# A change to a kernel

A Trainium2 kernel in Tile for eight cores. Each change is traced through the code before it is run; then its result is given, and at the end why.

## The inputs

From the reference program:

~~~python
kernel_name = 'mk_prb_d2_jaxref_r4_4eaf77'
~~~

The reference program's inputs, by name, type and shape, before any split over the cores:

~~~text
L0_attn_x: bfloat16 [8, 512, 256]
L0_attn_W_qkv: bfloat16 [256, 768]
L0_attn_b_qkv: bfloat16 [768]
L0_ffn_centroids: bfloat16 [8, 256]
L0_ffn_ln_g: bfloat16 [8, 256]
L0_ffn_ln_b: bfloat16 [8, 256]
L0_ffn_w1: bfloat16 [8, 1024, 256]
L0_ffn_b1: bfloat16 [8, 1024]
L0_ffn_w2: bfloat16 [8, 256, 1024]
L0_ffn_b2: bfloat16 [8, 256]
L1_attn_Wqkv_w: bfloat16 [768, 256]
L1_attn_Wqkv_b: bfloat16 [768]
L1_attn_conv_w: bfloat16 [256, 256, 3]
L1_attn_conv_b: bfloat16 [256]
L1_attn_out_w: bfloat16 [256, 256]
L1_attn_out_b: bfloat16 [256]
L1_ffn_U1: bfloat16 [256, 64]
L1_ffn_V1: bfloat16 [64, 1024]
L1_ffn_b1: bfloat16 [1024]
L1_ffn_U2: bfloat16 [1024, 64]
L1_ffn_V2: bfloat16 [64, 256]
L1_ffn_b2: bfloat16 [256]
~~~

## The kernel

This version passes the check below. Parts that the changes do not touch are left out, as marked.

~~~python
import struct
from concourse import mybir
import concourse.bass as bass
F32 = mybir.dt.float32
BF = mybir.dt.bfloat16
I32 = mybir.dt.int32
U32 = mybir.dt.uint32
F16 = mybir.dt.float16
AF = mybir.ActivationFunctionType
ALU = mybir.AluOpType
AX = mybir.AxisListType
NEG = -1e30
SHIFT0 = 30.0
CAP = 112
ALL8 = [list(range(8))]
# ... lines 16 to 21 left out
def fill(eng, ap, bits):
    return eng.memset(ap.bitcast(F32), struct.unpack("<f", struct.pack("<HH", bits, bits))[0])
# ... lines 24 to 26 left out
class Plan:
    LAT, TICK, BUSY, FAST, SLOW, SWITCH = 0.24, 3.413, 3060, 0.512e-3, 0.833e-3, 128
    def __init__(self, bufs):
        self.free = dict(P=0.0, V=0.0, A=0.0, G=0.0)
        self.slots = [0.0] * bufs
# ... lines 32 to 37 left out
        self.order = []
    def add(self, name, fn, deps=(), after=(), pe=(), post=(), pool=0, prio=0, lat=0.0, par=None):
        if pe and not isinstance(pe, (list, tuple)):
            pe = [(pe, 1.0, "f")]
        self.items.append((name, fn, tuple(deps), tuple(after), pe, tuple(post), pool, prio, lat, par))
    def start(self, it):
        name, fn, deps, after, pe, post, pool, prio, lat, par = it
        t = 0.0
        for d in deps:
# ... lines 47 to 49 left out
        if pe or not post:
            if par is not None and self.last[0] is not None and self.last[0] != par and pe[0][2] == "r":
                return max(t, self.last[1])
            return max(t, self.free["P"] + (0.0 if not pe or pe[0][2] == self.kind else 0.1))
        return t
    def run(self):
        while self.items:
            best = []
            for i, it in enumerate(self.items):
                if all(d in self.done for d in it[2]) and all(d in self.done for d in it[3]):
                    par = it[9]
                    beside = par is not None and self.last[0] is not None and self.last[0] != par
# ... lines 62 to 65 left out
            name, fn, deps, after, pe, post, pool, prio, lat, par = self.items.pop(i)
            fn()
            self.order.append((name, fn))
            if post and not pe:
                t = max(t, self.free[post[0][0]])
            if pe:
# ... lines 72 to 78 left out
                t = max(t + 0.02, self.free["P"])
                self.free["P"] = t
# ... lines 81 to 87 left out
def kernel(tc, ins, outs):
    nc = tc.nc
    PE, V, A, G = nc.tensor, nc.vector, nc.scalar, nc.gpsimd
# ... lines 91 to 93 left out
    order = tc.manual_schedule(engines={mybir.EngineType.PE, mybir.EngineType.DVE, mybir.EngineType.Activation, mybir.EngineType.Pool})
    order.__enter__()
    def nosync(later, earlier):
        tc.add_manual_dep(
            later.ins, earlier.ins.name,
            mybir.DependencyInfo(mybir.DependencyClass.NoSync, mybir.DependencyReason.DATA),
            reason="order")
    with tc.sbuf_pool(name="cst", bufs=1) as cp, \
# ... lines 102 to 115 left out
        fill(V, rows[:], 0)
# ... lines 117 to 150 left out
        v1 = cp.tile([64, 1024], BF, name="v1")
        nc.sync.dma_start(out=v1[:], in_=ins["L1_ffn_V1"][:, :])
# ... lines 153 to 161 left out
        fill(V, ones[:], B_ONE)
# ... lines 163 to 168 left out
        G.affine_select(out=ident[:], in_=ones[:], pattern=[[1, 128]], compare_op=ALU.is_equal, fill=0.0, base=0, channel_multiplier=-1)
        fill(V, wp0[:, :, :, 16:32], 0)
        fill(V, v32[:, :, :, 16:32], B_ONE)
        desc = cp.tile([128, 4, 8], F32, name="desc")
        G.iota(desc[:], pattern=[[0, 4], [-1, 8]], base=8, channel_multiplier=0, allow_small_or_imprecise_dtypes=True)
        eoff = cp.tile([1, 4, 8], BF, name="eoff")
        G.iota(eoff[:], pattern=[[0, 4], [CAP, 8]], base=0, channel_multiplier=0, allow_small_or_imprecise_dtypes=True)
        earlier = cp.tile([128, 128], BF, name="earlier")
        G.affine_select(out=earlier[:], in_=ones[:], pattern=[[1, 128]], compare_op=ALU.is_gt, fill=0.0, base=0, channel_multiplier=-1)
        slots = cp.tile([128, 8 * CAP], F16, name="slots")
        G.iota(slots[:], pattern=[[1, 8 * CAP]], base=0, channel_multiplier=0, allow_small_or_imprecise_dtypes=True)
        xT = wk.tile([128, 2, 512], BF, name="xT")
        vec = cp.tile([128, NR], F32, name="vec")
        st = wk.tile([128, 4, 6], F32, name="st")
# ... lines 183 to 185 left out
        for hb in range(2):
# ... lines 187 to 196 left out
            for t in (2 * hb, 2 * hb + 1):
                V.bn_stats(out=st[:, t, :], in_=x[:, t, :])
        for t in range(4):
            V.bn_aggr(out=mv[:, t, :], in_=st[:, t, :])
        ve = wk.tile([128, 4], F32, name="ve")
        V.tensor_scalar(out=ve[:], in0=mv[:, :, 1], scalar1=EPS, scalar2=None, op0=ALU.add)
        ve2 = wk.tile([128, 4], F32, name="ve2")
        V.tensor_scalar(out=ve2[:], in0=mv[:, :, 1], scalar1=1.0 + EPS, scalar2=EPS * EPS, op0=ALU.mult, op1=ALU.add)
        rstd = wk.tile([128, 4], F32, name="rstd")
        G.tensor_tensor(out=rstd[:], in0=ve[:], in1=mhalf[:], op=ALU.pow)
        s2 = wk.tile([128, 4], F32, name="s2")
        glast_const = G.tensor_tensor(out=s2[:], in0=ve2[:], in1=mhalf[:], op=ALU.pow)
        for k in range(2):
            G.tensor_copy(wp0[:, k, :, 0:16], w0[:, k, 0:512].rearrange("p (h d) -> p h d", d=16))
# ... lines 211 to 220 left out
        V.tensor_tensor(out=muc[:], in0=bcast(mv[:, :, 0], 8), in1=csum[:].unsqueeze(1).to_broadcast([128, 4, 8]), op=ALU.mult)
        V.tensor_tensor(out=aff[:], in0=pr[:], in1=muc[:], op=ALU.subtract)
        mx = wk.tile([128, 4], F32, name="mx")
        V.tensor_reduce(out=mx[:], in_=aff[:], axis=AX.X, op=ALU.max)
        eq = wk.tile([128, 4, 8], F32, name="eq")
        V.tensor_tensor(out=eq[:], in0=aff[:], in1=bcast(mx[:], 8), op=ALU.is_equal)
        xn = wk.tile([128, 4, 256], BF, name="xn")
        nmr = wk.tile([128, 4], F32, name="nmr")
        V.scalar_tensor_tensor(out=nmr[:], in0=mv[:, :, 0], scalar=-1.0, in1=rstd[:], op0=ALU.mult, op1=ALU.mult)
        for t in range(2):
            A.activation(out=xn[:, t, :], in_=x[:, t, :], func=AF.Identity, bias=nmr[:, t:t + 1], scale=rstd[:, t:t + 1])
        V.tensor_tensor(out=eq[:], in0=eq[:], in1=desc[:], op=ALU.mult)
        cm = wk.tile([128, 4], F32, name="cm")
        V.tensor_reduce(out=cm[:], in_=eq[:], axis=AX.X, op=ALU.max)
        oh = wk.tile([128, 4, 8], BF, name="oh")
        V.tensor_tensor(out=oh[:], in0=desc[:], in1=bcast(cm[:], 8), op=ALU.is_equal)
# ... lines 237 to 253 left out
        V.tensor_scalar(out=hn[:, 0, :], in0=x[:, 0, :], scalar1=mv[:, 0, 0:1], scalar2=s2[:, 0:1], op0=ALU.subtract, op1=ALU.mult)
        pos = wk.tile([128, 4, 8], F32, name="pos")
        V.tensor_tensor(out=pos[:], in0=pc[:], in1=oh[:], op=ALU.mult)
        ixs = wk.tile([128, 4], F32, name="ixs")
        V.tensor_reduce(out=ixs[:], in_=pos[:], axis=AX.X, op=ALU.add)
        S = wk.tile([128, 4, 8, CAP], BF, tag="b1", name="S")
        for t in range(4):
            V.tensor_scalar(out=S[:, t].rearrange("p e c -> p (e c)"), in0=slots[:], scalar1=ixs[:, t:t + 1], scalar2=None, op0=ALU.is_equal)
# ... lines 262 to 265 left out
        A.copy(vec[:], tpv[:])
        qkT = wk.tile([128, 2, 4, 512], BF, tag="b3", name="qkT0")
        qT, kT = qkT[:, 0], qkT[:, 1]
        def proj0(g, ek=V, eq_=A):
            for dst, off, bias, eng in ((kT, 512, R_K0, ek), (qT, 0, R_Q0, eq_)):
# ... lines 271 to 273 left out
                if eng is A:
                    A.activation(out=dst[:, g, :], in_=p[:], func=AF.Identity, bias=vec[:, bias + g:bias + g + 1], scale=1.0)
                else:
                    V.tensor_scalar(out=dst[:, g, :], in0=p[:], scalar1=vec[:, bias + g:bias + g + 1], scalar2=None, op0=ALU.add)
# ... lines 278 to 290 left out
        for k in range(2):
            for eh in range(2):
                p = ps_m.tile([128, 4, CAP], F32, tag="m", name="pd")
                for t in range(4):
                    PE.matmul(p[:], lhsT=hn[:, t, k * 128:(k + 1) * 128], rhs=S[:, t, eh * 4:eh * 4 + 4, :], start=(t == 0), stop=(t == 3))
# ... lines 296 to 299 left out
        with tc.collective(replica_groups=ALL8, shared_outs=[recv[:]], sems=1) as cc:
            inc = cc.remote_dma_broadcast_einops(
                recv.rearrange("p r k c -> p r (k c)"), disp.rearrange("p s k c -> p s (k c)"),
                remote_sem=cc.sems[0], rearrange="R P S F -> S P R F")
            cc.wait_inc(cc.sems[0], inc, acquire=[recv[:]])
        zl = wk.tile([128, 4], F32, name="zl")
        V.tensor_tensor(out=zl[:], in0=mx[:], in1=rstd[:], op=ALU.mult)
        alpha = wk.tile([128, 4], F32, name="alpha")
        A.activation(out=alpha[:], in_=zl[:], func=AF.Tanh, bias=0.0, scale=0.5)
        V.tensor_scalar(out=alpha[:], in0=alpha[:], scalar1=0.5, scalar2=0.5, op0=ALU.mult, op1=ALU.add)
        ixm = wk.tile([128, 4], F32, name="ixm")
        V.tensor_scalar(out=ixm[:], in0=ixs[:], scalar1=float(8 * CAP - 1), scalar2=None, op0=ALU.min)
# ... lines 312 to 315 left out
        w2T = wk.tile([128, 8, 256], BF, name="w2T")
        rx = wk.tile([128, 4, 256], F32, name="rx")
        G.tensor_tensor(out=rx[:], in0=x[:], in1=xn[:], op=ALU.add)
# ... lines 319 to 323 left out
        fill(G, wp1[:, :, :, 16:32], 0)
        cwp = cp.tile([128, 3, 2, 16, 32], BF, name="cwp")
        cwpf = cwp.rearrange("p a k h e -> p a k (h e)")
        fill(G, cwp[:, :, :, :, 16:32], 0)
        v4 = cp.tile([128, 4, 8, 2, 32], BF, name="v4")
        fill(G, v4[:], 0)
        negT = cp.tile([128, 2, 128], BF, name="negT")
        fill(G, negT[:], 0)
        G.affine_select(out=negT[:], in_=negT[:], pattern=[[0, 2], [1, 128]], compare_op=ALU.is_ge, fill=NEG, base=0, channel_multiplier=-1)
        negN = cp.tile([128, 512], BF, name="negN")
        fill(G, negN[:], 0)
        G.affine_select(out=negN[:, 384:512], in_=negN[:, 384:512], pattern=[[-1, 128]], compare_op=ALU.is_ge, fill=NEG, base=0, channel_multiplier=1)
        nident = cp.tile([128, 128], BF, name="nident")
        G.tensor_scalar(out=nident[:], in0=ident[:], scalar1=-1.0, scalar2=None, op0=ALU.mult)
# ... lines 338 to 340 left out
        fill(G, mpb[:], 0)
        hot = cp.tile([128, 4, 32], BF, name="hot")
        G.memset(hot[:], 1.0)
        G.affine_select(out=hot[:], in_=hot[:], pattern=[[1, 4], [-1, 32]], compare_op=ALU.is_equal, fill=0.0, base=0, channel_multiplier=0)
        G.memset(hot[:, 0, 4:32], 1.0)
        spread = cp.tile([128, 2, 4, 2, 16], BF, name="spread")
        idq = ident.rearrange("p (c s) -> p c s", s=32)
        for o in range(2):
            for c in range(0, 4, 2):
                G.tensor_copy(spread[:, o, c:c + 2], idq[:, c ^ 2:(c ^ 2) + 2, 2 * o:2 * o + 2].unsqueeze(3).to_broadcast([128, 2, 2, 16]))
        ctx1 = wk.tile([128, 2, 514], BF, name="ctx1")
        G.memset(ctx1[:, :, 0:1], 0.0)
        G.memset(ctx1[:, :, 513:514], 0.0)
        kz1 = wk.tile([128, 16, 512], BF, name="kz1")
        fill(G, kz1[:], 0)
        obs = cp.tile([128, 256], F32, name="obs")
        G.tensor_tensor(out=obs[:], in0=ob[:], in1=fb2[:], op=ALU.add)
        x1 = wk.tile([128, 4, 256], F32, name="x1")
        rd0 = wk.tile([128, 4, 16], F32, name="rd0")
        rh = wk.tile([128, 2, 8, CAP], BF, name="rh")
        hT = wk.tile([128, 8, 8, CAP], BF, tag="b2", name="hT")
        ysend = wk.tile([CAP, 8, 256], BF, name="ysend")
        yret = nc.dram_tensor("yret", [8 * CAP, 256], BF, kind="Internal")
        yg = [wk.tile([128, 256], BF, name=f"yg{t}") for t in range(4)]
        plan = Plan(6)
        Ps0, o0 = {}, {}
        n0c, fc = [0], [0.0]
        def score0(g, kt, pi):
            n0c[0] += 1
            ss = [ps_m.tile([128, 512], F32, tag="m", name="s0") for _ in range(2)]
            for i, hh in enumerate(PAIRS[pi]):
                PE.matmul(ss[i][:], lhsT=kT[32 * hh:32 * hh + 32, g, kt * 128:(kt + 1) * 128],
                          rhs=qT[32 * hh:32 * hh + 32, g, :], start=True, stop=True)
            P = pp.tile([128, 2, 512], BF, tag="P", bufs=8, name="P0")
            for i in range(2):
                A.activation(out=P[:, i, :], in_=ss[i][:], func=AF.Exp, bias=0.0, scale=1.0)
            Ps0[g, kt, pi] = P
        def value0(g, kt):
            if kt == 0:
                o0[g] = ps_o.tile([128, 512], F32, tag="o", name="o0")
            for hh in range(4):
                PE.matmul(o0[g][32 * hh:32 * hh + 32, :], lhsT=v32[:, kt, 4 * g + hh, :], rhs=Ps0[g, kt, hh % 2][:, hh // 2, :],
                          start=(kt == 0), stop=(kt == 3), skip_group_check=True)
        def norm0(g):
            T = pp.tile([128, 16, 32], F32, tag="T0", bufs=2, name="T0")
            V.transpose(out=T[:], in_=o0[g][:].rearrange("p (j m) -> p m j", m=16))
            V.reciprocal(out=rd0[:, g, :], in_=T[:, :, 16])
# ... lines 388 to 399 stand in the diff
            for q in (0, 1):
                plan.add(("proj0", g, q), lambda g=g, q=q: proj0_one(g, q), pe=1024, post=[("V", 0.6)], pool=1, prio=4)
        prev = None
        for g in range(4):
            for kt in range(4):
                for pi in range(2):
                    plan.add(("s0", g, kt, pi), lambda g=g, kt=kt, pi=pi: score0(g, kt, pi),
                             deps=[("proj0", g, q) for q in (0, 1)] if g >= 2 else [], after=([prev] if prev else []) + ([("v0", (4 * g + kt - 3) // 4, (kt - 3) % 4)] if 4 * g + kt >= 3 else []),
                             pe=[(512, 0.5, "r")], post=[("A", 0.93)], pool=2, prio=lambda: 8 if n0c[0] * 16.0 < 20 * fc[0] + 16 else 3, par=pi)
                    prev = ("s0", g, kt, pi)
                plan.add(("v0", g, kt), lambda g=g, kt=kt: value0(g, kt),
                         deps=[("s0", g, kt, 0), ("s0", g, kt, 1), ("projv", kt)] + ([("n0", g - 2)] if g >= 2 else []),
                         after=[("v0", g, kt - 1)] if kt else ([("v0", g - 1, 3)] if g else []), pe=[(512, 1.0, "c")], prio=8.5)
            plan.add(("n0", g), lambda g=g: norm0(g), deps=[("v0", g, 3)], post=[("V", 1.3), ("G", 0.5)], prio=5)
        def ew1(k):
            tp = ps_m.tile([128, 8, 128], BF, tag="m", name="tw1")
            for f in range(8):
                PE.transpose(tp[:, f, :], w1n[:, f, k * 128:(k + 1) * 128], ident[:])
            V.tensor_copy(w1T[:, k, :], tp[:].rearrange("p f c -> p (f c)"))
        def ew2(h):
            tp = ps_m.tile([128, 4, 2, 128], BF, tag="m", name="tw2")
            for f in range(4):
                for k in range(2):
                    PE.transpose(tp[:, f, k, :], w2n[:, k, (4 * h + f) * 128:(4 * h + f + 1) * 128], ident[:])
            V.tensor_copy(w2T[:, 4 * h:4 * h + 4, :], tp[:].rearrange("p f k c -> p f (k c)"))
        def scale_recv():
            for k in range(2):
                V.tensor_scalar(out=rh[:, k], in0=recv[:, :, k, :], scalar1=vec[:, R_LG + k:R_LG + k + 1], scalar2=vec[:, R_LB + k:R_LB + k + 1], op0=ALU.mult, op1=ALU.add)
        def ffn1(ch, f):
            fc[0] += 0.5
            p = ps_m.tile([128, 4, CAP], F32, tag="m", name="pf1")
            for k in range(2):
                PE.matmul(p[:], lhsT=w1T[:, k, f * 128:(f + 1) * 128], rhs=rh[:, k, ch * 4:ch * 4 + 4, :], start=(k == 0), stop=(k == 1))
            V.tensor_scalar(out=hT[:, f, ch * 4:ch * 4 + 4, :], in0=p[:], scalar1=vec[:, R_B1 + f:R_B1 + f + 1], scalar2=0.0, op0=ALU.add, op1=ALU.max)
        def ffn2(r):
            fc[0] += 1.0
            p = ps_m.tile([CAP, 256], F32, tag="m", name="pf2")
            for f in range(8):
                PE.matmul(p[:], lhsT=hT[:, f, r, :], rhs=w2T[:, f, :], start=(f == 0), stop=(f == 7))
            V.tensor_tensor(out=ysend[:, r, :], in0=p[:], in1=b2e[0:CAP, :], op=ALU.add)
        def send_back():
            yret3 = yret[:, :].rearrange("(r p) d -> p r d", p=CAP)
            with tc.collective(replica_groups=ALL8, shared_outs=[yret3], sems=1) as cc:
                inc = cc.remote_dma_broadcast_einops(
                    yret3, ysend[:], remote_sem=cc.sems[0], rearrange="R P S F -> S P R F")
                cc.wait_inc(cc.sems[0], inc, acquire=[yret3])
        def gather(t):
            G.indirect_dma_start(out=yg[t][:], out_offset=None, in_=yret[:, :], in_offset=bass.IndirectOffsetOnAxis(ap=ixi[t][:], axis=0))
# ... lines 448 to 452 left out
        plan.add("rh", scale_recv, deps=["recv"], post=[("V", 1.2)], prio=7)
        for ch in range(2):
            for f in range(8):
                plan.add(("f1", ch, f), lambda ch=ch, f=f: ffn1(ch, f), deps=["rh", ("ew1", 0), ("ew1", 1)], pe=896, post=[("V", 0.55)], pool=1, prio=7)
            for r in range(4 * ch, 4 * ch + 4):
                plan.add(("f2", r), lambda r=r: ffn2(r), deps=[("f1", ch, f) for f in range(8)] + [("ew2", 0), ("ew2", 1)], pe=2048, post=[("V", 0.35)], pool=1, prio=7)
        plan.add("ret", send_back, deps=[("f2", r) for r in range(8)], post=[("G", 3.0)], prio=8)
        for t in range(4):
            plan.add(("yg", t), lambda t=t: gather(t), deps=["ret"], after=[("yg", t - 1)] if t else [], post=[("G", 1.0)], lat=2.2, prio=8)
# ... lines 462 to 492 left out
        xn1 = wk.tile([128, 4, 256], BF, name="xn1")
        xn1T = wk.tile([128, 2, 512], BF, name="xn1T")
        def l1_stats(t):
            V.scalar_tensor_tensor(out=x1[:, t, :], in0=yg[t][:], scalar=alpha[:, t:t + 1], in1=rx[:, t, :], op0=ALU.mult, op1=ALU.add)
            V.bn_stats(out=st1[:, t, :], in_=x1[:, t, :])
            V.bn_aggr(out=mv1[:, t, :], in_=st1[:, t, :])
        def l1_rstd(hb):
            a, b = 2 * hb, 2 * hb + 2
            V.tensor_scalar(out=ve1[:, a:b], in0=mv1[:, a:b, 1], scalar1=EPS, scalar2=None, op0=ALU.add)
            G.tensor_tensor(out=rs1[:, a:b], in0=ve1[:, a:b], in1=mhalf[:, a:b], op=ALU.pow)
            if hb:
                V.scalar_tensor_tensor(out=nm1[:, a:b], in0=mv1[:, a:b, 0], scalar=-1.0, in1=rs1[:, a:b], op0=ALU.mult, op1=ALU.mult)
        def l1_norm(t):
            if t < 2:
                V.tensor_scalar(out=xn1[:, t, :], in0=x1[:, t, :], scalar1=mv1[:, t, 0:1], scalar2=rs1[:, t:t + 1], op0=ALU.subtract, op1=ALU.mult)
            else:
                A.activation(out=xn1[:, t, :], in_=x1[:, t, :], func=AF.Identity, bias=nm1[:, t:t + 1], scale=rs1[:, t:t + 1])
        def l1_bias(t):
            G.tensor_tensor(out=x1[:, t, :], in0=x1[:, t, :], in1=obs[:], op=ALU.add)
        def l1_trans(hb):
            tp = ps_m.tile([128, 2, 256], BF, tag="m", name="tp1")
            for i in range(2):
                for k in range(2):
                    PE.transpose(tp[:, k, i * 128:(i + 1) * 128], xn1[:, 2 * hb + i, k * 128:(k + 1) * 128], ident[:])
            (V.tensor_copy if hb == 0 else A.copy)(xn1T[:, :, hb * 256:(hb + 1) * 256], tp[:])
        def l1_qk(hb, g):
            hs = slice(hb * 256, (hb + 1) * 256)
            p = ps_m.tile([128, 2, 256], F32, tag="m", name="pqk1")
            for i, off in ((0, 512), (1, 0)):
                for k in range(2):
                    PE.matmul(p[:, i, :], lhsT=wp1f[:, k, off + g * 128:off + (g + 1) * 128], rhs=xn1T[:, k, hs], start=(k == 0), stop=(k == 1))
            V.tensor_scalar(out=k1T[:, g, hs], in0=p[:, 0, :], scalar1=vec[:, R_K1 + g:R_K1 + g + 1], scalar2=None, op0=ALU.add)
            A.activation(out=q1T[:, g, hs], in_=p[:, 1, :], func=AF.Identity, bias=vec[:, R_Q1 + g:R_Q1 + g + 1], scale=1.0)
        def l1_keyz(hb, g):
            hs = slice(hb * 256, (hb + 1) * 256)
            for hh in range(4):
                G.tensor_copy(kz1[32 * hh:32 * hh + 32, 4 * g + hh, hs], k1T[32 * hh:32 * hh + 32, g, hs])
        def l1_v(t):
            p = ps_m.tile([128, 256], F32, tag="m", name="pv1")
            for k in range(2):
                PE.matmul(p[:], lhsT=xn1T[:, k, t * 128:(t + 1) * 128], rhs=wt1[:, k, :], start=(k == 0), stop=False)
            PE.matmul(p[:], lhsT=ones[0:1, :], rhs=bv1[0:1, :], start=False, stop=True)
            for b in range(2):
                A.copy(v4[:, t, :, b, b * 16:b * 16 + 16], p[:].rearrange("p (c b d) -> p c b d", b=2, d=16)[:, :, b, :])
        for t in range(4):
            plan.add(("x1", t), lambda t=t: l1_stats(t), deps=[("yg", t), ("n0", t)], post=[("V", 1.0)], prio=9)
        for hb in range(2):
            ts = (2 * hb, 2 * hb + 1)
            plan.add(("rs", hb), lambda hb=hb: l1_rstd(hb), deps=[("x1", t) for t in ts], post=[("V", 0.1), ("G", 0.6), ("V", 0.07)], prio=9)
            for t in ts:
                plan.add(("xn1", t), lambda t=t: l1_norm(t), deps=[("rs", hb)], post=[("A", 0.5) if hb else ("V", 0.33)], prio=9)
                plan.add(("x1b", t), lambda t=t: l1_bias(t), deps=[("xn1", t)], post=[("G", 0.5)], prio=-1)
            plan.add(("xT1", hb), lambda hb=hb: l1_trans(hb), deps=[("xn1", t) for t in ts], pe=480, post=[("A", 0.48) if hb else ("V", 0.4)], pool=1, prio=9)
            for g in range(4):
                plan.add(("qk1", hb, g), lambda hb=hb, g=g: l1_qk(hb, g), deps=[("xT1", hb), ("tq1", 0), ("tq1", 1)], pe=1024, post=[("V", 0.39), ("A", 0.37)], pool=1, prio=(5.5, 4, 2.5, 2.5)[g] if hb else 9 - g)
# ... lines 548 to 554 stand in the diff
            V.scalar_tensor_tensor(out=ok[:], in0=rd0[:], scalar=1e25, in1=ok[:], op0=ALU.is_le, op1=ALU.mult)
            rank = cp.tile([128, 4], F32, name="rank")
            V.scalar_tensor_tensor(out=rank[:], in0=cm[:], scalar=float(CAP), in1=ixs[:], op0=ALU.mult, op1=ALU.add)
            V.tensor_scalar(out=rank[:], in0=rank[:], scalar1=9.0 * CAP - 0.5, scalar2=None, op0=ALU.is_le)
            V.tensor_tensor(out=ok[:], in0=ok[:], in1=bcast(rank[:], 16), op=ALU.mult)
            okm = cp.tile([128, 1], F32, name="okm")
            V.tensor_reduce(out=okm[:], in_=ok.rearrange("p t h -> p (t h)"), axis=AX.X, op=ALU.min)
            okb = cp.tile([128, 1], BF, name="okb")
# ... lines 563 to 576 stand in the diff
                for h8 in range(8):
                    h = 8 * hh8 + h8
# ... lines 579 to 585 stand in the diff
                        tp = ps_m.tile([128, 4, 128], BF, tag="m", name="tps")
                        for kt in range(4):
                            PE.transpose(tp[:, kt, :], P[:, 0, kt * 128:(kt + 1) * 128], ident[:])
                        V.tensor_copy(P[:, 1, :], tp[:].rearrange("p k q -> p (k q)"))
                        o = ps_m.tile([128, 32], F32, tag="m", name="os")
                        for kt in range(4):
                            PE.matmul(o[:], lhsT=P[:, 1, kt * 128:(kt + 1) * 128], rhs=v32[:, kt, h, :], start=(kt == 0), stop=(kt == 3))
                        V.reciprocal(out=sm[:, 1:2], in_=o[:, 16:17])
                        V.tensor_scalar(out=O[:, h8, t, :], in0=o[:, 0:16], scalar1=sm[:, 1:2], scalar2=None, op0=ALU.mult)
                nc.sync.dma_start(out=av[:, 8 * hh8:8 * hh8 + 8], in_=O[:])
            nc.sync.dma_start(out=x1[:], in_=attd[:, :].rearrange("(t p) d -> p t d", p=128))
            V.tensor_tensor(out=rx[:], in0=x[:], in1=xn[:], op=ALU.add)
            V.tensor_tensor(out=rx[:], in0=rx[:], in1=x1[:], op=ALU.add)
            for t in range(4):
                tp = ps_m.tile([128, 2, 128], BF, tag="m", name="tph")
                for k in range(2):
                    PE.transpose(tp[:, k, :], hn[:, t, k * 128:(k + 1) * 128], ident[:])
                V.tensor_copy(xT[:, :, t * 128:(t + 1) * 128], tp[:])
                V.memset(yg[t][:], 0.0)
            V.tensor_copy(ohf32[:], oh[:])
            for e in range(8):
                nc.sync.dma_start(out=w1n[:], in_=ins["L0_ffn_w1"][e].rearrange("(t p) d -> p t d", p=128))
                nc.sync.dma_start(out=w2n[:], in_=ins["L0_ffn_w2"][e].rearrange("(t p) f -> p t f", p=128))
                nc.sync.dma_start(out=b2e[:], in_=ins["L0_ffn_b2"][e].partition_broadcast(128))
                with nc.allow_non_contiguous_dma(reason="vectors of one expert"):
                    nc.sync.dma_start(out=evb[:, 0:2], in_=ins["L0_ffn_ln_g"][e].rearrange("(k p) -> p k", p=128))
                    nc.sync.dma_start(out=evb[:, 2:4], in_=ins["L0_ffn_ln_b"][e].rearrange("(k p) -> p k", p=128))
                    nc.sync.dma_start(out=evb[:, 4:12], in_=ins["L0_ffn_b1"][e].rearrange("(k p) -> p k", p=128))
                V.tensor_copy(evf[:], evb[:])
                for k in range(2):
                    ew1(k)
                    ew2(k)
                    V.tensor_scalar(out=xnT[:, k, :], in0=xT[:, k, :], scalar1=evf[:, k:k + 1], scalar2=evf[:, 2 + k:3 + k], op0=ALU.mult, op1=ALU.add)
                for f in range(8):
# ... lines 620 to 650 stand in the diff
                    segs.append((t, 128 * t, 128 * (t + 1)) if len(ts) > 1 else (t, 0, 128 * (t + 1)))
                ahead[0] += ts != (0,)
                sn = [ps_m.tile([128, 512], F32, tag="m", name="sn") for _ in range(2)]
                for t, c0, n in segs:
                    for i, hh in enumerate(PAIRS[pi]):
                        PE.matmul(sn[i][:, c0:c0 + n], lhsT=qsrc[32 * hh:32 * hh + 32, g, t * 128:(t + 1) * 128],
                                  rhs=k1T[32 * hh:32 * hh + 32, g, 0:n], start=True, stop=True, skip_group_check=True)
                for i, hh in enumerate(PAIRS[pi]):
                    for t, c0, n in segs:
                        V.tensor_tensor_reduce(out=junk[nR[0] % 4][:, 0:n], in0=sn[i][:, c0:c0 + n], in1=negN[:, 512 - n:512], scale=1.0, scalar=-3e38,
                                               op0=ALU.add, op1=ALU.max, accum_out=mpad[:, which, t % 2, g, hh:hh + 1])
                        nR[0] += 1
            def M(g):
                V.tensor_copy(mpb[:, which, :, g, 16::32], mpad[:, which, :, g, :])
            def Q(qb, g):
                p = ps_m.tile([128, 256], F32, tag="m", name="pqa")
                PE.matmul(p[:], lhsT=ident[:], rhs=qsrc[:, g, qb * 256:(qb + 1) * 256], start=True, stop=False, skip_group_check=True)
                for qt in range(2):
                    PE.matmul(p[:, qt * 128:(qt + 1) * 128], lhsT=mpb[:, which, qt, g, :], rhs=nident[:], start=False, stop=True, skip_group_check=True)
                A.copy(qsrc[:, g, qb * 256:(qb + 1) * 256], p[:])
            def segments(qb, blk):
                if qb == 0:
                    return [(0, 0, 0, 256), (1, 256, 128, 128)]
                return [(0, 0, 0, 256), (1, 256, 0, 256)] if blk == 0 else [(2, 0, 0, 256), (3, 256, 128, 128)]
            def S(qb, g, pi, blk):
                segs = segments(qb, blk)
                w = segs[-1][1] + segs[-1][3]
                ahead[0] -= 1
                ss = [ps_m.tile([128, 512], F32, tag="m", name="s1") for _ in range(2)]
                diag = qb == 0 or blk == 1
                for i, hh in enumerate(PAIRS[pi]):
                    if diag:
                        PE.matmul(ss[i].rearrange("p (b c) -> p b c", b=2)[:, :, 0:128], lhsT=ident[:], rhs=negT[:], start=True, stop=False, skip_group_check=True)
                    for kt, c0, q0, n in segs:
                        PE.matmul(ss[i][:, c0:c0 + n], lhsT=kz1[:, 4 * g + hh, kt * 128:(kt + 1) * 128],
                                  rhs=qsrc[:, g, qb * 256 + q0:qb * 256 + q0 + n], start=not diag, stop=True, skip_group_check=True)
                P = pp.tile([128, 2, 512], BF, tag="P", bufs=8, name="P1")
                for i in range(2):
                    A.activation(out=P[:, i, 0:w], in_=ss[i][:, 0:w], func=AF.Exp, bias=0.0, scale=0.25)
                Ps[qb, g, pi, blk] = P
            def N(qb, g, pi, blk):
                if qb not in acc:
                    acc[qb] = (ps_o.tile([128, 2, 256], F32, tag="o", name="num"), ps_o.tile([128, 256], F32, tag="o", name="den"))
                num, den = acc[qb]
                P = Ps[qb, g, pi, blk]
                for kt, c0, q0, n in segments(qb, blk):
                    fin = kt == (1 if qb == 0 else 3)
                    for dn in range(2):
                        for i, hh in enumerate(PAIRS[pi]):
                            h = 4 * g + hh
                            c, o, b = (h % 8) // 2, h // 8, h % 2
                            if dn == 0:
                                PE.matmul(num[32 * c:32 * c + 32, o, q0:q0 + n], lhsT=v4[:, kt, h // 2, b, :], rhs=P[:, i, c0:c0 + n],
                                          start=(kt == 0 and b == 0), stop=(fin and b == 1), skip_group_check=True)
                            else:
                                cd = c ^ 2
                                PE.matmul(den[32 * cd:32 * cd + 32, q0:q0 + n], lhsT=hot[:, 2 * o + b, :], rhs=P[:, i, c0:c0 + n],
                                          start=(kt == 0 and o == 0 and b == 0), stop=(fin and o == 1 and b == 1), skip_group_check=True)
            fin_ = {}
            def Fa(qb):
                num, den = acc[qb]
                denS = pp.tile([128, 256], F32, tag="denS", bufs=1, name="denS")
                A.copy(denS[:], den[:])
                numS = pp.tile([128, 2, 256], F32, tag="numS", bufs=2, name="numS")
                A.copy(numS[:], num[:])
                fin_[qb] = denS, numS
            def Fb(qb):
                rdn = pp.tile([128, 256], BF, tag="rdn", bufs=2, name="rdn")
                V.reciprocal(out=rdn[:], in_=fin_[qb][0][:])
                fin_[qb] += (rdn,)
            def Fc(qb):
                denS, numS, rdn = fin_[qb]
                lo = col0 + 256 * qb
                rb = ps_m.tile([128, 2, 256], F32, tag="m", name="rb")
                for o in range(2):
                    PE.matmul(rb[:, o, :], lhsT=spread[:, o].rearrange("p c b d -> p (c b d)"), rhs=rdn[:], start=True, stop=True)
                V.tensor_tensor(out=ctxT[:, :, lo:lo + 256], in0=numS[:], in1=rb[:], op=ALU.mult)
            lastR = []
            Rs = {(qb, g): [] for qb in range(2) for g in range(4)}
            def add_R(qb, g, pi, ts):
                n = sum(128 * (t + 1) for t in ts)
                plan.add((a, "R", g, pi, ts), lambda g=g, pi=pi, ts=ts: R(g, pi, ts), deps=qdeps(ts, g), after=list(lastR) + ([(a, "M", 0, g)] if qb else []) + ([("xT1", 1)] if a == 0 and g else []),
                         pe=[(n, 0.5, "r")], post=[("V", 2 * (n * 1.04e-3 + 0.07 * len(ts)))], pool=2,
                         prio=4 if ts == (0,) else lambda: 5 if ahead[0] < LEAD else 2, par=pi)
                Rs[qb, g].append((a, "R", g, pi, ts))
                lastR[:] = [(a, "R", g, pi, ts)]
            if a:
                for g in range(4):
                    for pi in (1, 0):
                        add_R(0, g, pi, (0,))
            for qb in range(2):
                for g in range(4):
                    for pi in (1, 0):
                        for ts in ([(1,) if a else (0, 1)] if qb == 0 else [(2,), (3,)]):
# ... lines 745 to 751 stand in the diff
                    for pi in range(2):
                        for blk in range(qb + 1):
                            u = (qb, g, pi, blk)
                            w = 384 if qb == 0 or blk == 1 else 512
                            mk = 512 if qb == 0 or blk == 1 else 0
                            plan.add((a, "S") + u, lambda u=u: S(*u), deps=[(a, "Q", qb, g)] + [("kz", hb, g) for hb in range(qb + 1)], after=lastS + (Ns[-2:-1] if Ns else []),
                                     pe=[(2 * w + mk, 1.0, "f")], post=[("A", 2 * (0.03 + w * 0.87e-3))], pool=2, prio=3)
                            lastS = [(a, "S") + u]
                            us.append((u, w))
                        if len(us) == 2:
                            name = (a, "N") + us[-1][0]
                            plan.add(name, lambda us=us: [N(*u) for u, _ in us],
                                     deps=[(a, "S") + u for u, _ in us] + [("v1", 2 * qb), ("v1", 2 * qb + 1)] + ([(a, "Fa", qb - 1)] if qb else [("n0", 3), (0, "Fa", 1)] if a else [("n0", 3)]),
                                     after=lastN, pe=[(sum(w for _, w in us), 1.0, "c")], prio=4)
                            lastN = [name]
                            Ns.append(name)
                            us = []
                plan.add((a, "Fa", qb), lambda qb=qb: Fa(qb), deps=lastN, post=[("A", 0.8)], prio=7)
                plan.add((a, "Fb", qb), lambda qb=qb: Fb(qb), deps=[(a, "Fa", qb)], post=[("V", 1.67)], prio=4)
                plan.add((a, "Fc", qb), lambda qb=qb: Fc(qb), deps=[(a, "Fb", qb)], pe=512, post=[("V", 0.6)], pool=1, prio=6)
            return lastS
        e1 = attention(0, q1T, 0, ctx1, 1, lambda ts, j: [("qk1", ts[0] // 2, j)], [])
        def conv(g, lo, hi):
            p = ps_m.tile([128, 512], F32, tag="m", name="pcv")
            n = 0
            for tap in range(3):
                for k in range(2):
                    PE.matmul(p[:, lo:hi], lhsT=cwpf[:, tap, k, g * 128:(g + 1) * 128], rhs=ctx1[:, k, lo + tap:hi + tap], start=(n == 0), stop=(n == 5))
                    n += 1
            A.activation(out=q2T[:, g, lo:hi], in_=p[:, lo:hi], func=AF.Identity, bias=vec[:, R_CV + g:R_CV + g + 1], scale=1.0)
        for part, (lo, hi) in enumerate(((0, 255), (255, 512))):
            for g in range(4):
                plan.add(("conv", part, g), lambda g=g, lo=lo, hi=hi: conv(g, lo, hi), deps=[(0, "Fc", part)] + [("tcw", i) for i in range(3)],
                         pe=6 * 257, post=[("A", 0.27)], pool=1, prio=(4.5 if g else 5) if part else 1)
        p1 = wk.tile([64, 512], BF, name="p1")
        gl = wk.tile([128, 8, 512], BF, tag="b1", name="gl")
        q2r = wk.tile([64, 512], BF, name="q2r")
        def lr1():
            p = ps_m.tile([64, 512], F32, tag="m", name="pp1")
            for k in range(2):
                PE.matmul(p[:], lhsT=u1[:, k, :], rhs=xn1T[:, k, :], start=(k == 0), stop=(k == 1))
            A.copy(p1[:], p[:])
        def lr2(f):
            p = ps_m.tile([128, 512], F32, tag="m", name="ph1")
            PE.matmul(p[:], lhsT=v1[:, f * 128:(f + 1) * 128], rhs=p1[:], start=True, stop=True)
            A.activation(out=gl[:, f, :], in_=p[:], func=AF.Gelu_apprx_tanh, bias=vec[:, R_F1 + f:R_F1 + f + 1], scale=1.0)
        def lr3():
            p = ps_m.tile([64, 512], F32, tag="m", name="pq2")
            for f in range(8):
                PE.matmul(p[:], lhsT=u2[:, f, :], rhs=gl[:, f, :], start=(f == 0), stop=(f == 7))
            V.tensor_copy(q2r[:], p[:])
        tiny = cp.tile([128, 1], F32, name="tiny")
        V.memset(tiny[:], 0.0)
        def exp_table():
            A.activation(out=tiny[:], in_=tiny[:], func=AF.Exp, bias=0.0, scale=1.0)
        plan.add("lr1", lr1, deps=[("xT1", 0), ("xT1", 1)], pe=1024, post=[("A", 0.48)], pool=1)
        for f in range(8):
            plan.add(("lr2", f), lambda f=f: lr2(f), deps=["lr1"], after=[(0, "Fa", 1) if f < 3 else (0, "Fc", 1)] + ([("lr2", f - 1)] if f else []), pe=512, post=[("A", 0.6 if f else 1.9)], pool=1, prio=4)
# ... lines 810 to 837 stand in the diff
~~~

## The check

Each version is built for the chip and then run in the instruction-level simulator with its race detector on. The run must end, and the outputs must be finite and agree with the reference within bounds. A version can fail by a data race, a semaphore race, a deadlock, NaN or inf, wrong values, a read of memory that it has not written, or a refusal by the build. The simulator fills memory that was never written with NaN and refuses most reads of bytes that still belong to an earlier tile. Tile gives a tile its slot at its first write; tiles of one tag take their slots in the order in which the code first writes them, while other ready work may be reordered; a deadlock over slots is found when the kernel is built. The race detector takes semaphore waits and drains, with what follows from them, as order. Queue order serves between TensorE's matmuls and transposes, except in the row-tile case below; on another engine it does not order a compute instruction's write after an earlier compute instruction's read, whatever the distance. It also counts as data races, when nothing orders them, two engines on one PSUM bank and 32-partition quadrant, reads included; two matmuls from different row tiles of one tiling mode into one bank and quadrant; and two Pool instructions in which different Q7 cores both read or both write the same 16 partitions, the cores being counted from each operand's start partition. A wait on an engine's compute instruction covers its earlier compute instructions. Most reads of SBUF or PSUM bytes last written under another tensor's name are refused, padding included.

## Change 1, to the kernel above

~~~diff
--- before.py
+++ after.py
@@ -388,12 +388,12 @@
             at = pp.tile([128, 256], F32, tag="at", bufs=2, name="at")
             V.tensor_tensor(out=at[:].rearrange("p (m d) -> p m d", d=16), in0=T[:, :, 0:16], in1=bcast(rd0[:, g, :], 16), op=ALU.mult)
             G.tensor_tensor(out=rx[:, g, :], in0=rx[:, g, :], in1=at[:], op=ALU.add)
-        def proj0_one(g, isq):
+        def proj0_one(g, isq, to=None):
             p = ps_m.tile([128, 512], F32, tag="m", name="pqk")
             dst, off, bias = (qT, 0, R_Q0) if isq else (kT, 512, R_K0)
             for k in range(2):
                 PE.matmul(p[:], lhsT=wp0f[:, k, off + g * 128: off + (g + 1) * 128], rhs=xnT[:, k, :], start=(k == 0), stop=(k == 1))
-            V.tensor_scalar(out=dst[:, g, :], in0=p[:], scalar1=vec[:, bias + g:bias + g + 1], scalar2=None, op0=ALU.add)
+            V.tensor_scalar(out=(dst if to is None else to)[:, g, :], in0=p[:], scalar1=vec[:, bias + g:bias + g + 1], scalar2=None, op0=ALU.add)
         for t in range(4):
             plan.add(("projv", t), lambda t=t: projv(t), pe=512, post=[("V", 0.45)], pool=1, prio=9)
         for g in (2, 3):
@@ -548,7 +548,9 @@
                 plan.add(("kz", hb, g), lambda hb=hb, g=g: l1_keyz(hb, g), deps=[("qk1", hb, g)], post=[("G", 1.3)], prio=4)
             for t in ts:
                 plan.add(("v1", t), lambda t=t: l1_v(t), deps=[("xT1", hb), ("tq1", 0), ("tq1", 1)], pe=768, post=[("A", 0.35)], pool=1, prio=4)
-        flag = cp.tile([1, 1], I32, name="flag")
+        gflag = cp.tile([1, 1], I32, name="gflag")
+        xo = [wk.tile([128, 514 if qb == 0 else 512], BF, name=f"xo{qb}") for qb in range(2)]
+        fill(G, xo[0][:, 512:514], 0)
         def flag0():
             ok = cp.tile([128, 4, 16], F32, name="ok")
             V.tensor_scalar(out=ok[:], in0=rd0[:], scalar1=1e-33, scalar2=None, op0=ALU.is_ge)
@@ -563,14 +565,17 @@
             V.tensor_copy(okb[:], okm[:])
             p = ps_m.tile([1, 1], F32, tag="m", name="pfl")
             PE.matmul(p[:], lhsT=okb[:], rhs=ones[:, 0:1], start=True, stop=True)
-            V.tensor_scalar(out=flag[:], in0=p[:], scalar1=127.5, scalar2=None, op0=ALU.is_lt)
+            V.tensor_scalar(out=xo[0][0:1, 512:513], in0=p[:], scalar1=128.5, scalar2=None, op0=ALU.is_lt)
         attd = nc.dram_tensor("attd", [512, 256], F32, kind="Internal")
         sm = cp.tile([128, 2], F32, name="sm")
         ohf32 = cp.tile([128, 4, 8], F32, name="ohf32")
         evb = cp.tile([128, 12], BF, name="evb")
         evf = cp.tile([128, 12], F32, name="evf")
-        hTs = hT.rearrange("p f r c -> p (f r c)")[:, 0:4096].rearrange("p (f t) -> p f t", f=8)
         def slow0():
+            qs, ks = every[1][:, 0:4, :], every[1][:, 4:8, :]
+            for g in range(4):
+                proj0_one(g, 0, ks)
+                proj0_one(g, 1, qs)
             av = attd[:, :].rearrange("(h j) (m d) -> (h j m) d", h=16, d=16).rearrange("(h t p) d -> p h t d", h=16, p=128)
             for hh8 in range(2):
                 O = pp.tile([128, 8, 4, 16], F32, tag="numS", bufs=2, name="Os")
@@ -579,7 +584,7 @@
                     g, r = h // 4, slice(32 * (h % 4), 32 * (h % 4) + 32)
                     for t in range(4):
                         s_ = ps_m.tile([128, 512], F32, tag="m", name="ss")
-                        PE.matmul(s_[:], lhsT=qT[r, g, t * 128:(t + 1) * 128], rhs=kT[r, g, :], start=True, stop=True)
+                        PE.matmul(s_[:], lhsT=qs[r, g, t * 128:(t + 1) * 128], rhs=ks[r, g, :], start=True, stop=True)
                         V.tensor_reduce(out=sm[:, 0:1], in_=s_[:], axis=AX.X, op=ALU.max, negate=True)
                         P = pp.tile([128, 2, 512], BF, tag="P", bufs=8, name="Pn")
                         A.activation(out=P[:, 0, :], in_=s_[:], func=AF.Exp, bias=sm[:, 0:1], scale=1.0)
@@ -620,31 +625,22 @@
                     p = ps_m.tile([128, 512], F32, tag="m", name="sf1")
                     for k in range(2):
                         PE.matmul(p[:], lhsT=w1T[:, k, f * 128:(f + 1) * 128], rhs=xnT[:, k, :], start=(k == 0), stop=(k == 1))
-                    V.tensor_scalar(out=hTs[:, f, :], in0=p[:], scalar1=evf[:, 4 + f:5 + f], scalar2=0.0, op0=ALU.add, op1=ALU.max)
+                    V.tensor_scalar(out=gl[:, f, :], in0=p[:], scalar1=evf[:, 4 + f:5 + f], scalar2=0.0, op0=ALU.add, op1=ALU.max)
                 for t in range(4):
                     p = ps_m.tile([128, 256], F32, tag="m", name="sf2")
                     for f in range(8):
-                        PE.matmul(p[:], lhsT=hTs[:, f, t * 128:(t + 1) * 128], rhs=w2T[:, f, :], start=(f == 0), stop=(f == 7))
+                        PE.matmul(p[:], lhsT=gl[:, f, t * 128:(t + 1) * 128], rhs=w2T[:, f, :], start=(f == 0), stop=(f == 7))
                     ye = pp.tile([128, 256], F32, tag="at", bufs=2, name="ye")
                     V.tensor_tensor(out=ye[:], in0=p[:], in1=b2e[:], op=ALU.add)
                     V.scalar_tensor_tensor(out=yg[t][:], in0=ye[:], scalar=ohf32[:, t, e:e + 1], in1=yg[t][:], op0=ALU.mult, op1=ALU.add)
-        def check0():
-            reg = nc.values_load(flag[0:1, 0:1], min_val=0, max_val=1)
-            kinds = ("x1", "rs", "xn1", "x1b", "xT1", "qk1", "kz", "v1", "lr1", "R", "M", "Q")
-            again = [fn for name, fn in plan.order if (name[1] if isinstance(name, tuple) and isinstance(name[0], int) else name[0] if isinstance(name, tuple) else name) in kinds]
-            keep = ahead[0]
-            with tc.If(reg > 0):
-                slow0()
-                for fn in again:
-                    fn()
-            ahead[0] = keep
-        plan.add("flag", flag0, deps=[("n0", 3)], post=[("V", 0.6), ("P", 0.1), ("V", 0.1)], pool=1, prio=9)
-        plan.add("check", check0, deps=["flag", ("xT1", 1)], prio=10)
+        plan.add("flag", flag0, deps=[("n0", 3)], after=[(1, "S", 0, 0, 0, 0)], post=[("V", 0.6), ("P", 0.1), ("V", 0.1)], pool=1, prio=0)
         nR = [0]
+        states = []
         ahead = [0]
         LEAD = 5
         def attention(a, qsrc, which, ctxT, col0, qdeps, sdeps):
             acc, Ps = {}, {}
+            states.extend((acc, Ps))
             def R(g, pi, ts):
                 segs = []
                 for t in ts:
@@ -745,7 +741,7 @@
                             add_R(qb, g, pi, ts)
                     plan.add((a, "M", qb, g), lambda g=g: M(g), deps=Rs[qb, g], after=[(a, "Q", qb - 1, g)] if qb else [], post=[("V", 0.08)], prio=6, lat=0.2)
                     plan.add((a, "Q", qb, g), lambda qb=qb, g=g: Q(qb, g), deps=[(a, "M", qb, g)], pe=512, post=[("A", 0.3)], pool=1, prio=6)
-            lastS, lastN, Ns = list(sdeps) + ["check"], [], []
+            lastS, lastN, Ns = list(sdeps), [], []
             for qb in range(2):
                 for g in range(4):
                     us = []
@@ -810,28 +806,39 @@
         plan.add("exp", exp_table, deps=[("lr2", 7)], post=[("A", 1.3)], prio=9)
         plan.add("lr3", lr3, deps=[("lr2", f) for f in range(8)], after=[(1, "S", 0, 1, 0, 0)], pe=4096, post=[("V", 0.55)], pool=1, prio=-1)
         ctx2 = wk.tile([128, 2, 512], BF, name="ctx2")
-        every = [wk.tile([128, 8, 512], BF, tag=f"b{i + 2}", name=f"every{i}") for i in range(2)]
+        every = [wk.tile([128, 8, 512 if i else 514], BF, name=f"every{i}", tag=f"b{i + 2}") for i in range(2)]
         outr = out.rearrange("r (t p) d -> p r t d", p=128)
         attention(1, q2T, 1, ctx2, 0, lambda ts, j: [("conv", 0 if ts == (0,) else 1, j)], ["exp"])
-        xo = [wk.tile([128, 2, 256], BF, name=f"xo{qb}") for qb in range(2)]
         def outp(t):
             p = ps_m.tile([128, 256], F32, tag="m", name="po")
             for k in range(2):
                 PE.matmul(p[:], lhsT=ctx2[:, k, t * 128:(t + 1) * 128], rhs=owt[:, k, :], start=(k == 0), stop=False)
             PE.matmul(p[:], lhsT=q2r[:, t * 128:(t + 1) * 128], rhs=v2[:], start=False, stop=True)
-            V.tensor_tensor(out=xo[t // 2][:, t % 2, :], in0=p[:], in1=x1[:, t, :], op=ALU.add)
+            V.tensor_tensor(out=xo[t // 2][:, t % 2 * 256:t % 2 * 256 + 256], in0=p[:], in1=x1[:, t, :], op=ALU.add)
         def finish(qb):
             ev = every[qb]
             with tc.collective(replica_groups=ALL8, shared_outs=[ev[:]], sems=1) as cc:
-                inc = cc.remote_dma_broadcast_einops(ev[:], xo[qb].rearrange("p a d -> p (a d)"), remote_sem=cc.sems[0], repeat="R p f -> S p R f")
+                inc = cc.remote_dma_broadcast_einops(ev[:], xo[qb][:], remote_sem=cc.sems[0], repeat="R p f -> S p R f")
                 cc.wait_inc(cc.sems[0], inc, acquire=[ev[:]])
-            ev4 = ev.rearrange("p r (t d) -> p r t d", d=256)
+            ev4 = ev[:, :, 0:512].rearrange("p r (t d) -> p r t d", d=256)
             for i in range(2):
                 (nc.sync, nc.scalar)[i if qb else 0].dma_start(out=outr[:, :, 2 * qb + i, :], in_=ev4[:, :, i, :])
         for t in range(4):
             plan.add(("po", t), lambda t=t: outp(t), deps=[(1, "Fc", t // 2), "lr3", "tow", ("x1b", t)], pe=768, post=[("V", 0.35)], pool=1, prio=3)
         for qb in range(2):
-            plan.add(("fin", qb), lambda qb=qb: finish(qb), deps=[("po", 2 * qb), ("po", 2 * qb + 1)], post=[("G", 3.0)], prio=3)
+            plan.add(("fin", qb), lambda qb=qb: finish(qb), deps=[("po", 2 * qb), ("po", 2 * qb + 1)] + ([] if qb else ["flag"]), post=[("G", 3.0)], prio=3)
+        def global_flag():
+            V.tensor_reduce(out=gflag[:], in_=every[0][0:1, :, 512], axis=AX.X, op=ALU.max)
+        plan.add("gflag", global_flag, deps=[("fin", 0)], post=[("V", 0.1)], prio=3)
         plan.run()
+        reg = nc.values_load(gflag[0:1, 0:1], min_val=0, max_val=1)
+        kinds = ("x1", "rs", "xn1", "x1b", "xT1", "qk1", "kz", "v1", "lr1", "lr2", "exp", "lr3", "conv", "R", "M", "Q", "S", "N", "Fa", "Fb", "Fc", "po", "fin")
+        with tc.If(reg > 0):
+            slow0()
+            for st in states:
+                st.clear()
+            for name, fn in plan.order:
+                if (name[1] if isinstance(name, tuple) and isinstance(name[0], int) else name[0] if isinstance(name, tuple) else name) in kinds:
+                    fn()
     order.__exit__(None, None, None)
     lp.__exit__(None, None, None)
~~~

### Trace

1. The hunks, in order.
 - `proj0_one` gains `to`, an optional destination.
 - `flag` becomes `gflag` (I32 [1,1]). `xo` moves up, with `xo[0]` widened to 514 columns and columns 512:514 filled by G.
 - `flag0` writes `xo[0][0:1, 512:513]`, and the threshold goes from 127.5 to 128.5.
 - `slow0` recomputes K and Q into `every[1]` (tag b3). `hTs` gives way to `gl` (tag b1).
 - `check0` is removed. `flag` now follows `(1,"S",0,0,0,0)`, and `states` collects `acc` and `Ps`.
 - `"check"` leaves `lastS`.
 - `every[0]` becomes [128,8,514] (tag b2). `finish` sends all of `xo[qb]`.
 - After `plan.run()` comes an `If` that runs `slow0` and replays most of the plan, collectives included.

2. Threshold. `okb` holds 0 or 1 per partition, so the matmul with `ones` gives at most 128. `is_lt 128.5` is therefore always 1. Every core takes the slow branch in the simulator, so slow code that a flag of 0 would have skipped now decides the output. It is designed to give the same answer, so this alone is not wrong; the slow path has to be traced.

3. Flag bytes. Column 512 starts at byte 1024 and the slice is 4 bytes, so `bitcast(F32)` covers exactly one word and is aligned. G zeroes all 128 partitions; V then overwrites partition 0, column 512, in the same tile, so Tile tracks the write after write. Column 513 stays zero. The send reads 514 written columns: `po` 0 and 1 write 0:256 and 256:512, and `fin 0` has `"flag"` among its deps.

4. Could cores disagree and hang in a collective? `global_flag` takes the max over `every[0][0:1, :, 512]`, eight values, one from each core, after `wait_inc(... acquire=[ev[:]])`. All cores get the same 1. The bf16 1.0 becomes integer 1 in `gflag`, within `min_val=0, max_val=1`. Input [1,8] reduced along X to [1,1] has the shape pattern of `okm`. The operand is SBUF on V and legal.

5. Planner names. `(1,"S",0,0,0,0)` is `(a,"S")+u` with `u=(0,0,0,0)`, created at the first g, pi and blk. That item does not depend on `flag`, and `lastS` no longer names `"check"`. No cycle appears: flag → fin 0 → gflag.

6. Slots. hT takes 8·8·112·2 = 14336 B and `every[0]` 8·514·2 = 8224 B, so b2 does not grow. qkT and `every[1]` are 8192 B each. S is 7168 B and gl 8192 B, as before. `xo[0]` grows by 4 B plus padding.

7. Old names at the late point. Does the slow path read qkT or hT after their slots went to `every`? The matmul now reads `qs` and `ks`, views of `every[1]`, written under that name by `proj0_one(g, 0, ks)` and `(g, 1, qs)` for g = 0..3. ks[:, g] is every[1][:, 4+g], 512 columns. `hTs` is replaced by `gl[:, f, :]`, written for f = 0..7 before the sf2 reads. `proj0_one` reads `xnT`, `wp0f` and `vec`; slow0 overwrites `xnT` only later, in its expert loop. The tags of a few tiles stand in left-out lines.

8. `every[1]` as scratch. First `finish(1)` receives into it and two DMAs read it out; V's new write is tracked behind both. Could a peer's second `fin 1` write land while `ks` is still read? `shared_outs=[ev[:]]` declares the buffer and the replay's `fin` follows slow0 in code, so the collective's readiness depends on local readers. The inside of the collective is not printed.

9. Output DRAM is written twice. The second out DMA reads `ev` after it is refilled; the refill follows the release of `ev` by the first out DMA, tracked on `ev`. The Trainium skill says the full completion count means the data landed, so that chain orders the two writes.

10. Source reuse: replayed `po` writes `xo` while the first send might still read it? That is a write after a DMA read of a tile, which Tile's access history covers if the broadcast is registered like other DMAs. `wait_inc` itself waits for receipt, so this rests on unprinted tracking.

11. Attention in slow0. For h = 0: g = 0, partitions 0:32, four t, each a 512-wide score bank. Max, exp, four transposes and four matmuls with `v32[:, kt, h, :]` follow; column 16 of v32 is ones, so `o[:, 16:17]` is the denominator. h = 15 gives g = 3, partitions 96:128. Different row tiles use separate `s_` tiles, reused only after readers. `av` flattens to h·512 + q, with q = 16j + m. The fast path puts q = (j m) at row 32h + j, columns 16m + d: the same place.

12. The attd round trip is DRAM written then read on `nc.sync`. Two DMAs on one queue are not ordered by the queue, according to the Trainium skill, so Tile's tracking of `attd` must supply the wait. `yret`, likewise an `nc.dram_tensor`, is read by `gather` after its collective, but through an explicit acquire; the tracking here is likely rather than printed.

13. Experts. xT is hn transposed, and each e applies its gain and bias into `xnT`, then w1T, `gl`, w2T, b2e. `yg` starts at zero and adds `ohf32[:, t, e]` times the result. Only one e is nonzero per token. `alpha` is untouched.

14. Replay state. `rx` and `yg` are rebuilt, so `x1` is recomputed before `x1b` adds `obs`: no double bias. `Q` edits q1T and q2T in place, but `qk1` and `conv` rewrite them. `acc` and `Ps` are cleared, so `N` allocates fresh banks; `fin_[qb]` is reassigned by `Fa` before `Fb` appends. `kz1`, `v4` and `ctx1` keep their zero padding. `tiny` goes 0, 1, e: finite. `lr2` rewrites `gl` after slow0's reads.

15. Does `for st in states` break anything? It rebinds the statistics tile `st`, but printed closures use `st1`. The kinds filter handles `(a,"R",...)` by `name[1]` and strings whole. The order list respects deps, and tags P, numS and m are filled and drained in the order that already worked, minus some users.

16. Weighing. The forced branch gives a second full computation with matching layout, no stale name and agreeing cores. The riskiest new access is `every[1]` as scratch between two collectives, closed by `shared_outs=[ev[:]]` with the tile's own history. Residual risk: collectives inside an `If`, `xo` reuse and `attd` ordering, where a race would be the likeliest failure. The forecast is a pass.

Verdict before the run: it passes the check (chance of passing: 66 in 100).

### Result

The version passed the check.

## Why change 1 passed

A near version deadlocked:

~~~text
concourse.bass_interp.DeadlockException: Deadlock detected!
Tile every1_437 (needed by I-2715, InstRemoteDMABroadcastHostgenTriggerAnt from kernel.py::819) is waiting for a slot of tag 'b3' of pool 'wk' (bufs=1); all of that tag's slots are held by qkT0_293.
If the tiles on a line above must be live at the same time, raise bufs= for their tag or give some of them another tag.
Core 0, ins I-2716, InstRegisterAlu from kernel.py::819 deadlocked waiting for instruction I-2715, InstRemoteDMABroadcastHostgenTriggerAnt from kernel.py::819 to start in instruction I-2716
[cut]
~~~

From that version to this one:

~~~diff
--- before.py
+++ after.py
@@ -389,10 +389,10 @@
             V.tensor_tensor(out=at[:].rearrange("p (m d) -> p m d", d=16), in0=T[:, :, 0:16], in1=bcast(rd0[:, g, :], 16), op=ALU.mult)
             G.tensor_tensor(out=rx[:, g, :], in0=rx[:, g, :], in1=at[:], op=ALU.add)
-        def proj0_one(g, isq):
+        def proj0_one(g, isq, to=None):
             p = ps_m.tile([128, 512], F32, tag="m", name="pqk")
             dst, off, bias = (qT, 0, R_Q0) if isq else (kT, 512, R_K0)
             for k in range(2):
                 PE.matmul(p[:], lhsT=wp0f[:, k, off + g * 128: off + (g + 1) * 128], rhs=xnT[:, k, :], start=(k == 0), stop=(k == 1))
-            V.tensor_scalar(out=dst[:, g, :], in0=p[:], scalar1=vec[:, bias + g:bias + g + 1], scalar2=None, op0=ALU.add)
+            V.tensor_scalar(out=(dst if to is None else to)[:, g, :], in0=p[:], scalar1=vec[:, bias + g:bias + g + 1], scalar2=None, op0=ALU.add)
         for t in range(4):
             plan.add(("projv", t), lambda t=t: projv(t), pe=512, post=[("V", 0.45)], pool=1, prio=9)
@@ -573,7 +573,8 @@
         evf = cp.tile([128, 12], F32, name="evf")
         def slow0():
+            qs, ks = every[1][:, 0:4, :], every[1][:, 4:8, :]
             for g in range(4):
-                proj0_one(g, 0)
-                proj0_one(g, 1)
+                proj0_one(g, 0, ks)
+                proj0_one(g, 1, qs)
             av = attd[:, :].rearrange("(h j) (m d) -> (h j m) d", h=16, d=16).rearrange("(h t p) d -> p h t d", h=16, p=128)
             for hh8 in range(2):
@@ -584,5 +585,5 @@
                     for t in range(4):
                         s_ = ps_m.tile([128, 512], F32, tag="m", name="ss")
-                        PE.matmul(s_[:], lhsT=qT[r, g, t * 128:(t + 1) * 128], rhs=kT[r, g, :], start=True, stop=True)
+                        PE.matmul(s_[:], lhsT=qs[r, g, t * 128:(t + 1) * 128], rhs=ks[r, g, :], start=True, stop=True)
                         V.tensor_reduce(out=sm[:, 0:1], in_=s_[:], axis=AX.X, op=ALU.max, negate=True)
                         P = pp.tile([128, 2, 512], BF, tag="P", bufs=8, name="Pn")
~~~

It could most easily have broken at tag b3. `qkT` and `every[1]` share it, and the message gives `bufs=1`. `every[1]` takes the slot at its first write, in `finish(1)` inside `plan.run()`. `slow0` now runs after `plan.run()`, in the `If`.

In the near version `proj0_one(g, 0)` and `proj0_one(g, 1)` wrote `kT` and `qT` there, and `lhsT=qT[r, g, ...], rhs=kT[r, g, :]` read them. `qkT0` then kept accesses that come after the broadcast in code, so its slot could not be released. The message reports the result: `every1_437`, needed by I-2715, `InstRemoteDMABroadcastHostgenTriggerAnt`, waits for a slot held by `qkT0_293`.

`qs, ks = every[1][:, 0:4, :], every[1][:, 4:8, :]`, the `to` argument and the matmul on `qs`/`ks` move the late work to the tile that already owns the slot. The printed uses of `qkT` then end in the plan's `proj0` and `score0`.

The deciding rule, from message and code: a tag's only slot passes on only after the earlier tile's last access in the code. The kernel before the change also used `qT`/`kT` in `slow0`, but `check0` ran inside the plan, and the second attention's scores waited on `"check"`, so it preceded `finish(1)`.

On a chip. No chip run of this version is shown, and a pass in the simulator leaves that open.

The trace in hindsight. Step 7 decided it: it asks whether `qkT` or `hT` is used after `every` takes their slots, and quotes the lines that prevent it. It treats this as a stale read; the near version's failure was a slot deadlock.

Step 10 is false: "`wait_inc` itself waits for receipt". By default it executes nothing; later accesses to the `acquire=` buffers wait for the count, and `xo` is not among them.

The trace's numbers recount correctly. The pass settles, for the simulator only, the doubts in steps 8, 10 and 12 over `every[1]`, `xo` and `attd`. Steps 8 and 10 rested on the unprinted collective, step 12 on a guess about tracking, step 7 partly on left-out tiles.

To carry over. When a fallback moves behind the point where a later tile takes a single-slot tag, check that it no longer touches the earlier tile of that tag, for writes as well as reads.
